# Gated cross-attention with layer norms, then a ternary-weight gated feed-forward block

A Trainium2 kernel in raw Bass, and a series of changes to it. Each change is traced through the code, then its result is given.

The kernel gives each engine its own instruction queue and orders them with counting semaphores; PE, ACT, DVE and Pool each run a prologue, a loop and a tail. The first part takes up one batch element per `step` and carries it through the next steps: projections, scores, softmax, values, a norm and an output projection added into `x2`. Beside it the three feed-forward matrices are made ternary, quarter by quarter: SP loads a quarter into `stage`, ACT sums magnitudes while using `wq` as scratch, Pool rounds in `stage`, and DVE's `weight_clip` writes the clipped values into `wq` and counts them in `wq_done`. The second part runs 16 row tiles through `up`, `silu`, `hmul`, quantization, `turn_h` and `down`. Eight PSUM banks are shared by both parts, so before a matmul overwrites a bank, PE has to know through semaphores that the bank's last reader has finished.

## The inputs

The reference program's inputs, by name, type and shape:

~~~text
x: float32 [8, 256, 512]
ctx_2048: float32 [8, 256, 512]
g_xattn: float32 [1]
g_ffn: float32 [1]
L0_xattn_theta_w: float32 [128, 256]
L0_xattn_theta_b: float32 [128]
L0_xattn_phi_w: float32 [128, 256]
L0_xattn_phi_b: float32 [128]
L0_xattn_g_w: float32 [128, 256]
L0_xattn_g_b: float32 [128]
L0_xattn_ln_gamma: float32 [128, 512]
L0_xattn_ln_beta: float32 [128, 512]
L0_xattn_out_w: float32 [256, 128]
L0_xattn_out_b: float32 [256]
L0_ffn_w1: float32 [2048, 512]
L0_ffn_w2: float32 [2048, 512]
L0_ffn_w3: float32 [512, 2048]
~~~

## The kernel

This version passes the check below. Parts that the changes do not touch are left out, as marked.

~~~python
from contextlib import ExitStack
import concourse.bass as bass
from concourse import mybir
F32 = mybir.dt.float32
BF16 = mybir.dt.bfloat16
F32R = mybir.dt.float32r
ALU = mybir.AluOpType
ACT = mybir.ActivationFunctionType
AX_X = mybir.AxisListType.X
P = 128
ROUND = 1.5 * 2.0 ** 23
LN_EPS = 1e-5
RMS_EPS = 1e-6
QUANT_EPS = 1e-5
QMAX = 127.0
def wait_apart(eng, sem, value, passed):
    eng.wait_ge(sem, value)
    eng.sem_inc(passed, 1)
class Tally:
    def __init__(self, sem):
        self.sem, self.n, self.moved = sem, 0, 0
    def inc(self, ins):
        ins.then_inc(self.sem, 1)
        self.n += 1
    def value(self):
        return self.moved + self.n
    def wait(self, eng):
        eng.wait_ge(self.sem, self.value())
    def enter(self, turns, per_turn):
        self.moved, self.start, self.per_turn = turns * per_turn, self.n, per_turn
# ... lines 31 to 34 left out
def gated_cross_attention_bitffn(nc, x, ctx_in, gates_in, biases_in, theta_wt, phi_wt, g_wt, gamma, beta, out_wt, w1t, w2t, w3t,
                                 out):
    B, D, T = x.shape
    L = theta_wt.shape[1]
    FF = w1t.shape[1]
    DH = D // P
    TC = T // P
    NT = B * DH
    KI = T // P
    KF = FF // P
    FC = FF // 512
    WCOLS = KI * FF
    WCH = WCOLS // 4
    WAB = WCOLS // 8
# ... lines 49 to 54 left out
    with ExitStack() as ctx:
        def sb(name, shape, dt=F32):
            return ctx.enter_context(nc.sbuf_tensor(name, shape, dt))
        def ps(name, shape, dt=F32):
            return ctx.enter_context(nc.psum_tensor(name, shape, dt))
        def sem(name):
            return ctx.enter_context(nc.semaphore(name))
# ... lines 62 to 121 left out
        junk = stage[:, S1 + 8 * T:S1 + 9 * T]
        banks = [ps(f"bank{n}", [P, 512]) for n in range(8)]
        b_th, b_ph, b_gt = banks[0], banks[1], banks[2]
        b_sc = [banks[0], banks[1], banks[3], banks[4]]
        b_pt = banks[5:7]
        b_at = [banks[3], banks[4]]
        b_st = banks[7]
        b_u1 = [banks[0], banks[2]]
        b_u2 = [banks[1], banks[3]]
        b_first = [(banks[0], banks[1]), (banks[0], banks[1]), (banks[5], banks[6]), (banks[0], banks[1])]
        b_hT = [banks[4], banks[5]]
        b_dn = banks[6]
        b_xT = banks[7]
        (consts_loaded, ident_made, gates_ready, xvar_ready, xrstd_ready, xn_ready, xc_made, proj_done, th_ready,
         ph_ready, g_ready, sc_done, smax_ready, exp_done, rsum_ready, pnorm_ready, pT_done, pT_ready,
         tx_done, lmean_ready, mu_done, dev_ready, var_done, txvar_ready, txrstd_ready, gam_done,
         hn_ready, z_ready, out_done, x2_ready, wabs_done, wpart_ready, wtot_done, winv_ready, wround_done,
         wq_done) = [sem(n) for n in (
            "consts_loaded", "ident_made", "gates_ready", "xvar_ready", "xrstd_ready", "xn_ready", "xc_made",
# ... lines 141 to 151 left out
            "fvar_ready", "y_ready", "frstd_ready", "fms_ready", "fr_ready", "fqs_ready", "xq_ready", "xt_done", "xT_ready",
            "up1_done", "up2_done", "sil_done", "hm_done", "sq_done", "hms_ready", "hr_ready", "qs_ready",
            "hq_ready", "hT_done", "hTa_ready", "hTb_ready", "dn_done", "xo_ready")]
        xo_free = [sem(f"xo_free{k}") for k in range(2)]
        dve_chain, pool_chain = sem("dve_chain"), sem("pool_chain")
        s12_ready = sem("s12_ready")
        xnm_ready = sem("xnm_ready")
        waits_passed = sem("waits_passed")
        last_hq_ready = sem("last_hq_ready")
        thl_ready, phl_ready = sem("thl_ready"), sem("phl_ready")
        NSMALL, NPROJ, NCONST = 2, 3, 3
        block = ctx.enter_context(nc.Block())
        @block.sync
        def _(sp):
            def load_batch(b):
                s = b % 2
                if b >= 2:
                    sp.wait_ge(xc_made, 2 * (b - 1))
                    sp.wait_ge(xn_ready, 2 * (b - 1))
# ... lines 171 to 173 left out
            def load_weight(k, quarters=range(4)):
                n = w_views[k].shape[1] // 4
                for c in quarters:
                    if k >= 1:
                        sp.wait_ge(w_loaded[c], 16 * k)
                    if k == 2:
                        sp.wait_ge(wq_done, c + 1)
                    dst = stage[:, (k % 2) * WCOLS + c * WCH:(k % 2) * WCOLS + (c + 1) * WCH]
                    sp.dma_start(dst.rearrange("p (k f) -> p k f", k=n), w_views[k][:, n * c:n * (c + 1), :])\
# ... lines 183 to 186 left out
            for dst, src in ((gam[:, :], gamma), (bet[:, :], beta), (out_w[:, :], out_wt)):
                sp.dma_start(dst, src).then_inc(consts_loaded, 16)
            load_batch(1)
            load_weight(0)
# ... lines 191 to 208 left out
        def _(pool):
# ... lines 210 to 232 left out
            def weight_round(k, chunks):
                for c in chunks:
                    if c == 0:
                        wait_apart(pool, winv_ready, k + 1, waits_passed)
                    src = stage[:, (k % 2) * WCOLS + c * WCH:(k % 2) * WCOLS + (c + 1) * WCH]
                    nc.gpsimd.tensor_scalar(src, src, winv[:, 0:1], ROUND, ALU.mult, ALU.add).then_inc(wround_done, 1)
# ... lines 239 to 242 left out
            def tx_root(i):
                inv_root(tsc[:, 5:6], tsc[:, 4:5], txvar_ready, i + 1, txrstd_ready)
            def normalise(i, chunks):
                if chunks[0] == 0:
                    wait_apart(pool, rsum_ready, i + 1, waits_passed)
                for c in chunks:
                    nc.gpsimd.tensor_scalar(prob[:, c], prob[:, c], rsum[:, c:c + 1], 1.0, ALU.mult, ALU.mult)\
                        .then_inc(pnorm_ready, 1)
            def step(i, s, turn, before=True, weight=None):
                inv_root(xrs[:, :], xve[:, :], xvar_ready, i + 2, xrstd_ready)
                if weight is not None and s == 1:
                    weight_round(weight, (0, 1))
                pool.wait_ge(xrstd_ready, i + 2)
                wait_apart(pool, proj_done, 3 * i + 3, waits_passed)
                x_norm(i + 1, 1 - s)
                if weight is not None and s == 0:
                    weight_round(weight, (2, 3))
                if before:
                    residual(i + 1, 1 - s, turn + s)
                normalise(i, (0,))
                if before:
                    tx_root(i - 1)
                normalise(i, (1, 2, 3))
                if not before:
                    residual(i + 1, 1 - s, turn + s)
# ... lines 268 to 289 left out
            def root_h(t):
                inv_root(hsc[:, 3:4], hsc[:, 2:3], hms_ready, t + 1, hr_ready)
            def hidden_quant(t, k, last=False):
# ... lines 293 to 296 left out
                for half in halves:
                    part = h_sb[k][:, half * FF // 2:(half + 1) * FF // 2]
                    nc.gpsimd.tensor_scalar(part, part, hsc[:, 5:6], ROUND, ALU.mult, ALU.add).then_inc(pool_chain, 1)
                    link.n += 1
                for half in halves:
                    wait_apart(pool, pool_chain, link.value() - (len(halves) - 1 - half), waits_passed)
                    nc.gpsimd.tensor_scalar(hq[:, half * FF // 2:(half + 1) * FF // 2],
                                            h_sb[k][:, half * FF // 2:(half + 1) * FF // 2], -ROUND, 1.0,
                                            ALU.add, ALU.mult).then_inc(hq_ready, 1)
            def pair(u, last=False):
                if not last:
                    prep_root(u + 1)
# ... lines 309 to 320 left out
                inv_root(fsc[:, 3], fsc[:, 2], fms_ready, u + 1, fr_ready)
            prep_root(0)
            prep_root_square(0)
            weight_round(B // 2 - 2, (0,))
            prep_quant(0)
            weight_round(B // 2 - 2, (1,))
            tx_root(B - 2)
            normalise(B - 1, range(TC))
            weight_round(B // 2 - 2, (2, 3))
            pair(0)
            with pool.Fori(1, NT // 2 - 1) as u:
                link.enter(u - 1, 6)
                pair(u)
                link.leave(NT // 2 - 2)
            pair(NT // 2 - 1, last=True)
        @block.scalar
        def _(act):
            for dst, src in ((theta_w, theta_wt), (phi_w, phi_wt), (g_w, g_wt)):
                act.dma_start(dst[:, :, :], src.rearrange("(h p) l -> p h l", p=P)).then_inc(proj_w_loaded, 16)
            act.dma_start(biases[:, :], biases_in).then_inc(small_loaded, 16)
            act.dma_start(gates[:, :], gates_in.rearrange("(a n) -> a n", a=1).to_broadcast([P, 2]))\
# ... lines 342 to 344 left out
            def weight_abs(k, c):
                if c % 2 == 0:
                    act.wait_ge(w_loaded[c // 2], 16 * (k + 1))
                if c == 0:
                    if not (isinstance(k, int) and k == 0):
                        wait_apart(act, wpart_ready, k, waits_passed)
                src = stage[:, bass.ds((k % 2) * WCOLS + c * WAB, WAB)]
                nc.scalar.activation(wq[:, bass.ds(k * WCOLS + c * WAB, WAB)], src, ACT.Abs,
                                     accum_out=wsum[:, c:c + 1]).then_inc(wabs_done, 1)
            def center(u, k):
                wait_apart(act, fvar_ready, 2 * u + 2, waits_passed)
                if not (isinstance(u, int) and u == 0):
                    wait_apart(act, xq_ready, u, waits_passed)
                nc.scalar.activation(y_sb[:, k], x2[:, bass.ds((2 * u + k) * T, T)], ACT.Identity,
                                     bias=fsc[:, 12, k:k + 1]).then_inc(y_ready, 1)
            def evac_x(u, bank=b_xT):
                act.wait_ge(xt_done, u + 1)
                nc.scalar.copy(xT, bank[:, :].bitcast(BF16)).then_inc(xT_ready, 1)
            def relu(i):
                act.wait_ge(hn_ready, i + 1)
                nc.scalar.activation(hn[:, :], hn[:, :], ACT.Relu).then_inc(z_ready, 1)
            def evac_p(i, chunks):
                for c in chunks:
                    act.wait_ge(pT_done, 4 * i + c + 1)
                    nc.scalar.copy(probT[:, c], b_pt[c % 2][:, :]).then_inc(pT_ready, 1)
            def i_is_last(i):
                return isinstance(i, int) and i == B - 1
            def step(i, s, before=True, older=True, weight=None):
                half = 4 * (1 - s)
                def piece(n):
                    if weight is not None:
                        weight_abs(weight, half + n)
                act.wait_ge(proj_done, 3 * i + 1)
                nc.scalar.activation(th[:, 0], b_th[:, :], ACT.Identity, bias=biases[:, 0:1]).then_inc(th_ready, 1)
                piece(0)
                act.wait_ge(proj_done, 3 * i + 2)
                nc.scalar.activation(ph[:, 0], b_ph[:, :], ACT.Identity, bias=biases[:, 1:2]).then_inc(ph_ready, 1)
                if older:
                    relu(i - 2)
                act.wait_ge(proj_done, 3 * i + 3)
                nc.scalar.copy(gs[:, s], b_gt[:, :]).then_inc(g_ready, 1)
                piece(1)
                if i_is_last(i):
                    center(0, 0)
                    center(0, 1)
                if before:
                    evac_p(i - 1, (0, 1))
                piece(2)
                if before:
                    evac_p(i - 1, (2, 3))
                if i_is_last(i):
                    evac_x(0, banks[5])
                piece(3)
                for c in range(TC):
                    if c == 0 and not (isinstance(i, int) and i == 0):
                        act.wait_ge(rsum_ready, i)
                    act.wait_ge(smax_ready, 4 * i + c + 1)
                    nc.scalar.activation(prob[:, c], b_sc[c][:, :], ACT.Exp, bias=nmax[:, c:c + 1],
                                         accum_out=esum[:, c:c + 1]).then_inc(exp_done, 1)
            step(0, 0, before=False, older=False)
            step(1, 1, older=False, weight=0)
# ... lines 406 to 409 left out
            step(B - 1, 1)
            def silu(t, k, c, u):
                if c == 0 and k == 0:
                    act.wait_ge(s12_ready, 2 * u + 2)
                act.wait_ge(up1_done, 4 * t + c + 1)
                bank = b_first[c][0] if isinstance(t, int) and t == 0 else b_u1[c % 2]
                nc.scalar.activation(sil[:, c % 2], bank[:, :], ACT.Silu, scale=s12[:, 0, k:k + 1])\
                    .then_inc(sil_done, 1)
            def square(t, k, c):
                act.wait_ge(hm_done, 4 * t + c + 1)
                if c == 0 and not (isinstance(t, int) and t == 0):
                    act.wait_ge(hms_ready, t)
                if c > 0:
                    act.wait_ge(sq_done, 4 * t + c)
                nc.scalar.activation(junk, h_sb[k][:, c * 512:(c + 1) * 512], ACT.Square,
                                     accum_out=ssq[:, c:c + 1]).then_inc(sq_done, 1)
            def evac_h(t):
                for half, ready in enumerate((hTa_ready, hTb_ready)):
                    act.wait_ge(hT_done, 2 * t + 1 + half)
                    nc.scalar.copy(hT_sb[:, half * FF // 2:(half + 1) * FF // 2], b_hT[half][:, :].bitcast(BF16))\
                        .then_inc(ready, 1)
            def tile(t, k, u, before=True, prep=True):
                silu(t, k, 0, u)
                silu(t, k, 1, u)
                square(t, k, 0)
                silu(t, k, 2, u)
                square(t, k, 1)
                if before:
                    evac_h(t - 1)
                silu(t, k, 3, u)
                square(t, k, 2)
                square(t, k, 3)
                if k == 0 and prep:
                    center(u + 1, 0)
                    center(u + 1, 1)
                if k == 1 and prep:
                    evac_x(u + 1)
            silu(0, 0, 0, 0)
            relu(B - 2)
            square(0, 0, 0)
            evac_p(B - 1, range(TC))
            silu(0, 0, 1, 0)
            square(0, 0, 1)
            silu(0, 0, 2, 0)
            square(0, 0, 2)
            silu(0, 0, 3, 0)
            relu(B - 1)
            square(0, 0, 3)
            center(1, 0)
            center(1, 1)
            tile(1, 1, 0)
            with act.Fori(1, NT // 2 - 1) as u:
                tile(2 * u, 0, u)
                tile(2 * u + 1, 1, u)
            tile(NT - 2, 0, NT // 2 - 1, prep=False)
            tile(NT - 1, 1, NT // 2 - 1, prep=False)
            evac_h(NT - 1)
        @block.vector
        def _(dve):
            link = Tally(dve_chain)
            V = nc.vector
            def x_stats(b, s, turn):
                dve.wait_ge(x_loaded[s], 16 * turn)
                for o in range(DH):
                    link.inc(V.bn_stats(xst[:, o], x_sb[:, s, o]))
            def x_mean(b):
                wait_apart(dve, dve_chain, link.value(), waits_passed)
                for o in range(DH):
                    link.inc(V.bn_aggr(xmv[:, o], xst[:, o]))
                link.wait(dve)
                if not (isinstance(b, int) and b == 0):
                    dve.wait_ge(xn_ready, 2 * b)
                V.tensor_scalar(xnm[:, :], xmv[:, :, 0], -1.0, None, ALU.mult).then_inc(xnm_ready, 1)
                V.tensor_scalar(xve[:, :], xmv[:, :, 1], LN_EPS, None, ALU.add).then_inc(xvar_ready, 1)
            def row_max(i, c):
                dve.wait_ge(sc_done, 4 * i + c + 1)
                V.tensor_reduce(nmax[:, c:c + 1], b_sc[c][:, :], AX_X, ALU.max, negate=True)\
                    .then_inc(smax_ready, 1)
            def weight_scale(k):
                dve.wait_ge(wtot_done, k + 1)
                link.inc(V.tensor_scalar(wmt[:, :], b_st[:, 4:5], 1.0 / WCOLS, QUANT_EPS, ALU.mult, ALU.max))
                link.wait(dve)
                V.tensor_copy(wmean[:, bass.ds(k, 1)], wmt[:, :])
                V.reciprocal(winv[:, :], wmt[:, :]).then_inc(winv_ready, 1)
            def weight_clip(k, c):
                dve.wait_ge(wround_done, 4 * k + c + 1)
                dst = wq[:, bass.ds(k * WCOLS + c * WCH, WCH)]
                src = stage[:, bass.ds((k % 2) * WCOLS + c * WCH, WCH)]
                link.inc(V.tensor_scalar(dst, src, ROUND, 1.0, ALU.subtract, ALU.min))
                link.wait(dve)
                V.tensor_scalar(dst, dst, -1.0, None, ALU.max).then_inc(wq_done, 1)
# ... lines 501 to 504 left out
            def low_parts(i):
                low_part(i, th, b_th, 0, th_ready, thl_ready)
                low_part(i, ph, b_ph, 1, ph_ready, phl_ready)
            def weight_part(k):
                dve.wait_ge(wabs_done, 8 * k + 8)
                V.tensor_reduce(wpart[:, :], wsum[:, :], AX_X, ALU.add).then_inc(wpart_ready, 1)
            def tx_var(i):
                dve.wait_ge(var_done, i + 1)
                V.tensor_scalar(tsc[:, 4:5], b_st[:, 1:2], LN_EPS, None, ALU.add).then_inc(txvar_ready, 1)
            def tx_norm(i):
                dve.wait_ge(txrstd_ready, i + 1)
                dve.wait_ge(gam_done, i + 1)
                V.scalar_tensor_tensor(hn[:, :], hn[:, :], tsc[:, 5:6], bet[:, :], ALU.mult, ALU.add)\
                    .then_inc(hn_ready, 1)
            def add_out(i):
                for o in range(DH):
                    dve.wait_ge(out_done, 2 * i + o + 1)
                    dve.wait_ge(xc_made, 2 * i + o + 1)
                    at = x2[:, bass.ds((2 * i + o) * T, T)]
                    V.scalar_tensor_tensor(at, b_at[o][:, :], tg[:, 0:1], at, ALU.mult, ALU.add).then_inc(x2_ready, 1)
            def tx_mean(i):
                dve.wait_ge(tx_done, i + 1)
                link.inc(V.bn_stats(tst[:, :], b_gt[:, :]))
                wait_apart(dve, dve_chain, link.value(), waits_passed)
                link.inc(V.bn_aggr(tmv[:, :], tst[:, :]))
                link.wait(dve)
                V.tensor_tensor(tsc[:, 0:1], tmv[:, 0:1], biases[:, 2:3], ALU.add).then_inc(lmean_ready, 1)
            def tx_dev(i):
                dve.wait_ge(mu_done, i + 1)
                link.inc(V.tensor_tensor(tsc[:, 1:2], biases[:, 2:3], b_st[:, 0:1], ALU.subtract))
                link.wait(dve)
                link.inc(V.tensor_tensor(tsc[:, 2:3], tmv[:, 0:1], tsc[:, 1:2], ALU.add))
                link.wait(dve)
                V.scalar_tensor_tensor(tsc[:, 3:4], tsc[:, 2:3], tsc[:, 2:3], tmv[:, 1:2], ALU.mult, ALU.add)\
                    .then_inc(dev_ready, 1)
            def tx_gamma(i):
                if not (isinstance(i, int) and i == 0):
                    dve.wait_ge(out_done, 2 * i)
                V.scalar_tensor_tensor(hn[:, :], b_gt[:, :], tsc[:, 1:2], gam[:, :], ALU.add, ALU.mult)\
                    .then_inc(gam_done, 1)
            def sum_inverse(i):
                dve.wait_ge(exp_done, 4 * i + 4)
                V.reciprocal(rsum[:, :], esum[:, :]).then_inc(rsum_ready, 1)
            def step(i, s, turn, before=True, older=True, weight=None):
                if weight is not None and s == 1:
                    weight_part(weight)
                x_stats(i + 1, 1 - s, turn + s)
                if older:
                    tx_norm(i - 2)
                x_mean(i + 1)
                low_parts(i)
                if weight is not None and s == 1:
                    weight_scale(weight)
                if older:
                    add_out(i - 2)
                if weight is not None:
                    for c in ((2, 3), (0, 1))[s]:
                        weight_clip(weight, c)
                if before:
                    tx_mean(i - 1)
                row_max(i, 0)
                if before:
                    tx_dev(i - 1)
                row_max(i, 1)
                row_max(i, 2)
                row_max(i, 3)
                if before:
                    tx_var(i - 1)
                    tx_gamma(i - 1)
                sum_inverse(i)
            x_stats(0, 0, 1)
            x_mean(0)
            step(0, 0, 1, before=False, older=False)
            dve.wait_ge(gates_ready, 1)
            dve.wait_ge(consts_loaded, 16 * NCONST)
            step(1, 1, 1, older=False)
            step(2, 0, 2)
            PER = 4 * 2 + 4 * 2 + 1 + 4
            with dve.Fori(2, B // 2) as j:
                link.enter(j - 2, PER)
# ... lines 585 to 587 left out
            def fix_factors():
                dve.wait_ge(winv_ready, 3)
                link.inc(V.tensor_scalar(fk[:, :], wmean[:, :], 1.0 / QMAX, None, ALU.mult))
                link.wait(dve)
                link.inc(V.tensor_scalar(fk[:, 2:3], fk[:, 2:3], tg[:, 1:2], None, ALU.mult))
                link.wait(dve)
            def x2_tile(t):
                return x2[:, bass.ds(t * T, T)]
            def row_stats(u, k):
                link.inc(V.bn_stats(fst[:, k], x2_tile(2 * u + k)))
            def prep_mean(u):
                wait_apart(dve, dve_chain, link.value(), waits_passed)
                for k in range(2):
                    link.inc(V.bn_aggr(fmv[:, k], fst[:, k]))
                link.wait(dve)
                V.tensor_scalar(fsc[:, 12], fmv[:, :, 0], -1.0, None, ALU.mult).then_inc(fvar_ready, 1)
                V.tensor_scalar(fsc[:, 0], fmv[:, :, 1], LN_EPS, None, ALU.add).then_inc(fvar_ready, 1)
            def prep_square(u):
                dve.wait_ge(frstd_ready, u + 1)
                link.inc(V.tensor_tensor(fsc[:, 4], fmv[:, :, 1], fsc[:, 1], ALU.mult))
                link.wait(dve)
                link.inc(V.tensor_tensor(fsc[:, 5], fsc[:, 4], fsc[:, 1], ALU.mult))
                link.wait(dve)
                V.tensor_scalar(fsc[:, 2], fsc[:, 5], RMS_EPS, None, ALU.add).then_inc(fms_ready, 1)
            def prep_max(u, k):
                dve.wait_ge(y_ready, 2 * u + 1 + k)
                link.inc(V.tensor_reduce(fsc[:, 6, k:k + 1], y_sb[:, k], AX_X, ALU.max, apply_absolute_value=True))
            def prep_scale(u, n):
                if n == 0:
                    dve.wait_ge(fr_ready, u + 1)
                else:
                    link.wait(dve)
                if n == 0:
                    link.inc(V.tensor_tensor(fsc[:, 7], fsc[:, 1], fsc[:, 3], ALU.mult))
                elif n == 1:
                    link.inc(V.tensor_tensor(fsc[:, 8], fsc[:, 6], fsc[:, 7], ALU.mult))
                elif n == 2:
                    link.inc(V.tensor_scalar(fsc[:, 9], fsc[:, 8], QUANT_EPS, None, ALU.max))
                elif n == 3:
                    link.inc(V.reciprocal(fsc[:, 10], fsc[:, 9]))
                else:
                    V.scalar_tensor_tensor(fsc[:, 11], fsc[:, 10], QMAX, fsc[:, 7], ALU.mult, ALU.mult)\
                        .then_inc(fqs_ready, 1)
            def set_scales(u):
                V.tensor_scalar(s12[:, 0], fsc[:, 9], fk[:, 0:1], None, ALU.mult).then_inc(s12_ready, 1)
                V.tensor_scalar(s12[:, 1], fsc[:, 9], fk[:, 1:2], None, ALU.mult).then_inc(s12_ready, 1)
                dve.wait_ge(s12_ready, 2 * u + 2)
            def hmul(t, k, c):
                dve.wait_ge(up2_done, 4 * t + c + 1)
                dve.wait_ge(sil_done, 4 * t + c + 1)
                if c == 0 and not (isinstance(t, int) and t < 2):
                    dve.wait_ge(hq_ready, 2 * (t - 1))
                bank = b_first[c][1] if isinstance(t, int) and t == 0 else b_u2[c % 2]
                V.scalar_tensor_tensor(h_sb[k][:, c * 512:(c + 1) * 512], bank[:, :], s12[:, 1, k:k + 1],
                                       sil[:, c % 2], ALU.mult, ALU.mult).then_inc(hm_done, 1)
            def absmax(t, k, c):
                dve.wait_ge(hm_done, 4 * t + c + 1)
                link.inc(V.tensor_reduce(m4[:, c:c + 1], h_sb[k][:, c * 512:(c + 1) * 512], AX_X, ALU.max,
                                         apply_absolute_value=True))
            def mean_square(t):
                dve.wait_ge(sq_done, 4 * t + 4)
                link.inc(V.tensor_reduce(hsc[:, 1:2], ssq[:, :], AX_X, ALU.add))
                link.wait(dve)
                V.tensor_scalar(hsc[:, 2:3], hsc[:, 1:2], 1.0 / FF, RMS_EPS, ALU.mult, ALU.add).then_inc(hms_ready, 1)
            def hidden_scale(t, k):
                link.inc(V.tensor_reduce(hsc[:, 0:1], m4[:, :], AX_X, ALU.max))
                mean_square(t)
                dve.wait_ge(hr_ready, t + 1)
                link.inc(V.tensor_scalar(hsc[:, 4:5], hsc[:, 0:1], hsc[:, 3:4], QUANT_EPS, ALU.mult, ALU.max))
                link.wait(dve)
                link.inc(V.reciprocal(hsc[:, 6:7], hsc[:, 4:5]))
                link.wait(dve)
                V.scalar_tensor_tensor(hsc[:, 5:6], hsc[:, 6:7], QMAX, hsc[:, 3:4], ALU.mult, ALU.mult)\
                    .then_inc(qs_ready, 1)
                link.inc(V.tensor_scalar(dq[:, k:k + 1], hsc[:, 4:5], fk[:, 2:3], None, ALU.mult))
                link.wait(dve)
            def down(t, k, u):
                dve.wait_ge(dn_done, t + 1)
                dve.wait_ge(xo_free[k], 16 * (u + 1))
                V.scalar_tensor_tensor(xo[:, k], b_dn[:, :], dq[:, k:k + 1], x2_tile(t), ALU.mult, ALU.add)\
                    .then_inc(xo_ready, 1)
            def tile(t, k, u, down_before=True, prep=True):
                even, odd = k == 0 and prep, k == 1 and prep
                hmul(t, k, 0)
                if odd:
                    prep_max(u + 1, 1)
                if even:
                    row_stats(u + 1, 0)
                hmul(t, k, 1)
                if even:
                    row_stats(u + 1, 1)
                if odd:
                    prep_scale(u + 1, 1)
                absmax(t, k, 0)
                if odd:
                    prep_scale(u + 1, 2)
                    prep_scale(u + 1, 3)
                hmul(t, k, 2)
                if odd:
                    prep_scale(u + 1, 4)
                if even:
                    prep_mean(u + 1)
                if down_before:
                    down(t - 2, k, u - 1)
                absmax(t, k, 1)
                hmul(t, k, 3)
                if even:
                    prep_square(u + 1)
                absmax(t, k, 2)
                absmax(t, k, 3)
                link.wait(dve)
                hidden_scale(t, k)
                if odd:
                    set_scales(u + 1)
                if even:
                    prep_scale(u + 1, 0)
                    prep_max(u + 1, 0)
            weight_part(B // 2 - 2)
            row_stats(0, 0)
            row_stats(0, 1)
            prep_mean(0)
            tx_norm(B - 3)
            low_parts(B - 1)
            prep_square(0)
            weight_scale(B // 2 - 2)
            add_out(B - 3)
            fix_factors()
            prep_max(0, 0)
            prep_max(0, 1)
            for n in range(5):
                prep_scale(0, n)
            set_scales(0)
            weight_clip(B // 2 - 2, 0)
            tx_mean(B - 2)
            row_max(B - 1, 0)
            tx_dev(B - 2)
            row_max(B - 1, 1)
            row_max(B - 1, 2)
            row_max(B - 1, 3)
            tx_var(B - 2)
            tx_gamma(B - 2)
            sum_inverse(B - 1)
            tx_norm(B - 2)
            weight_clip(B // 2 - 2, 1)
            hmul(0, 0, 0)
            absmax(0, 0, 0)
            add_out(B - 2)
            row_stats(1, 0)
            row_stats(1, 1)
            prep_mean(1)
            weight_clip(B // 2 - 2, 2)
            tx_mean(B - 1)
            hmul(0, 0, 1)
            tx_dev(B - 1)
            tx_gamma(B - 1)
            absmax(0, 0, 1)
            tx_var(B - 1)
            hmul(0, 0, 2)
            tx_norm(B - 1)
            weight_clip(B // 2 - 2, 3)
            absmax(0, 0, 2)
            hmul(0, 0, 3)
            prep_square(1)
            absmax(0, 0, 3)
            add_out(B - 1)
            link.wait(dve)
            hidden_scale(0, 0)
            prep_scale(1, 0)
            prep_max(1, 0)
            tile(1, 1, 0, down_before=False)
            FPER = 2 * (4 + 5) + 4 + 2 + 2 + 4
            with dve.Fori(1, NT // 2 - 1) as u:
                link.enter(u - 1, FPER)
                tile(2 * u, 0, u)
                tile(2 * u + 1, 1, u)
                link.leave(NT // 2 - 2)
            tile(NT - 2, 0, NT // 2 - 1, prep=False)
            tile(NT - 1, 1, NT // 2 - 1, prep=False)
            last_half = h_sb[1][:, FF // 2:]
            link.inc(V.tensor_scalar(last_half, last_half, hsc[:, 5:6], ROUND, ALU.mult, ALU.add))
            link.wait(dve)
            dve.wait_ge(hT_done, 2 * NT - 2)
            V.tensor_scalar(hq[:, FF // 2:], last_half, -ROUND, 1.0, ALU.add, ALU.mult).then_inc(last_hq_ready, 1)
            down(NT - 2, 0, NT // 2 - 1)
            down(NT - 1, 1, NT // 2 - 1)
        @block.tensor
        def _(pe):
            mm, tr = nc.tensor.matmul, nc.tensor.transpose
            def static_zero(i):
                return isinstance(i, int) and i == 0
            def project(i, s, turn):
                if static_zero(i):
                    pe.wait_ge(proj_w_loaded, 16 * NPROJ)
                pe.wait_ge(c_loaded[s], 16 * turn)
                if not static_zero(i):
                    pe.wait_ge(exp_done, 4 * i - 3)
                for h in range(DH):
                    last = mm(b_th[:, :], theta_w[:, h], c_sb[:, s, h], start=h == 0, stop=h == DH - 1)
                last.then_inc(proj_done, 1)
                if not static_zero(i):
                    pe.wait_ge(exp_done, 4 * i - 2)
                pe.wait_ge(xn_ready, 2 * i + 2)
                for h in range(DH):
# ... lines 791 to 797 left out
                    for h in range(DH):
                        last = mm(b_gt[:, c * P:(c + 1) * P], xn[:, h, c * P:(c + 1) * P], g_w[:, h],
                                  start=h == 0, stop=h == DH - 1)
                last.then_inc(proj_done, 1)
            def out_proj(i, halves, last=False):
                if static_zero(i) and halves[0] == 0:
                    pe.wait_ge(consts_loaded, 16 * NCONST)
                if last and halves[0] == 0:
                    pe.wait_ge(x2_ready, 2 * i)
                elif halves[0] == 0:
                    pe.wait_ge(exp_done, 4 * i + 8)
                pe.wait_ge(z_ready, i + 1)
                for o in halves:
                    mm(b_at[o][:, :], out_w[:, o * P:(o + 1) * P], hn[:, :], start=True, stop=True).then_inc(out_done, 1)
            def values(i, s, out_half=None, last=False):
                if static_zero(i):
                    pe.wait_ge(ident_made, 7)
                pe.wait_ge(pnorm_ready, 4 * i + 4)
                def contract(c):
                    pe.wait_ge(pT_ready, 4 * i + c + 1)
                    if c == 0 and not last:
                        pe.wait_ge(g_ready, i + 2)
                    return mm(b_gt[:, :], gs[:, s, c * P:(c + 1) * P], probT[:, c], start=c == 0, stop=c == TC - 1)
                for c in range(TC):
                    if c >= 2 or not static_zero(i):
                        pe.wait_ge(pT_ready, 4 * i + c - 1)
                    for tc in range(TC):
                        last_tr = tr(b_pt[c % 2][:, tc * P:(tc + 1) * P], prob[:, tc, c * P:(c + 1) * P], ident[:, :])
                    last_tr.then_inc(pT_done, 1)
                    if c < DH and out_half is not None:
                        out_half(i - 1, (c,))
                    if c >= 1:
                        contract(c - 1)
                contract(TC - 1).then_inc(tx_done, 1)
            def mean_mm(i):
                pe.wait_ge(lmean_ready, i + 1)
                if not static_zero(i):
                    pe.wait_ge(txvar_ready, i)
                mm(b_st[:, 0:1], avg[:, :], tsc[:, 0:1], start=True, stop=True).then_inc(mu_done, 1)
            def var_mm(i):
                pe.wait_ge(dev_ready, i + 1)
                mm(b_st[:, 1:2], avg[:, :], tsc[:, 3:4], start=True, stop=True).then_inc(var_done, 1)
# ... lines 840 to 846 left out
            def step(i, s, turn, before=True, older=True, weight=None):
                project(i, s, turn)
                if weight is not None and s == 1:
                    pe.wait_ge(wpart_ready, weight + 1)
                    pe.wait_ge(txvar_ready, i - 1)
                    mm(b_st[:, 4:5], avg[:, :], wpart[:, :], start=True, stop=True).then_inc(wtot_done, 1)
                if before:
                    values(i - 1, 1 - s, out_proj if older else None)
                for c in range(TC):
                    if c == 2 and isinstance(i, int) and i == B - 1:
                        turn_x(0, b_pt[0])
                    if c == 0:
                        pe.wait_ge(thl_ready, i + 1)
                        pe.wait_ge(phl_ready, i + 1)
                    if c >= 2 and older:
                        pe.wait_ge(x2_ready, 2 * i + c - 5)
                    elif c >= 2 and before:
                        pe.wait_ge(exp_done, 4 * i + c - 3)
                    for n, (a, b) in enumerate(((0, 0), (0, 1), (1, 0))):
                        last = mm(b_sc[c][:, :], th[:, a, c * P:(c + 1) * P], ph[:, b], start=n == 0, stop=n == 2)
                    last.then_inc(sc_done, 1)
                    if c == 1 and before:
                        if weight is not None and s == 1:
                            pe.wait_ge(winv_ready, weight + 1)
                        mean_mm(i - 1)
                if before:
                    var_mm(i - 1)
# ... lines 874 to 877 left out
                step(2 * j + 1, 1, j + 1, weight=j - 1)
            step(B - 2, 0, B // 2)
            step(B - 1, 1, B // 2, weight=B // 2 - 2)
            def up(t, k, c):
                first = static_zero(t)
                if first and c == 0:
                    pe.wait_ge(exp_done, 4 * B - 2)
                    pe.wait_ge(xT_ready, 1)
                    pe.wait_ge(wq_done, 8)
                elif first and c == 2:
                    pe.wait_ge(pT_ready, 4 * B)
                elif first:
                    pe.wait_ge(hm_done, (c + 1) // 2)
                elif isinstance(t, int) and t == 1 and c == 0:
                    pe.wait_ge(hm_done, 4)
                elif isinstance(t, int) and t == 1 and c == 1:
                    pe.wait_ge(x2_ready, NT)
                    pe.wait_ge(gam_done, B)
                else:
                    pe.wait_ge(hm_done, 4 * t + c - 1)
                pair = b_first[c] if first else (b_u1[c % 2], b_u2[c % 2])
                for w, (bank, done) in enumerate(zip(pair, (up1_done, up2_done))):
                    for q in range(KI):
                        at = w * WCOLS + q * FF + c * 512
                        last = mm(bank[:, :], xT[:, (k * KI + q) * P:(k * KI + q + 1) * P], wq[:, at:at + 512],
                                  start=q == 0, stop=q == KI - 1)
                    last.then_inc(done, 1)
            def turn_h(t):
                for half in range(2):
                    if isinstance(t, int) and t == NT - 1 and half == 1:
                        pe.wait_ge(last_hq_ready, 1)
                    else:
                        pe.wait_ge(hq_ready, 2 * t + half + 1)
                    if not static_zero(t):
                        pe.wait_ge((hTa_ready, hTb_ready)[half], t)
                    for n in range(KF // 2):
                        at = (half * KF // 2 + n) * P
                        last = tr(b_hT[half][:, :].bitcast(BF16)[:, n * P:(n + 1) * P], hq[:, at:at + P], identb[:, :])
                    last.then_inc(hT_done, 1)
            def down(t, turn=None):
                if not static_zero(t):
                    pe.wait_ge(xo_ready, t)
                else:
                    pe.wait_ge(wq_done, 12)
                for q in range(KF):
                    if q == KF // 2 and turn is not None:
                        turn_x(turn)
                    if q % (KF // 2) == 0:
                        pe.wait_ge((hTa_ready, hTb_ready)[q // (KF // 2)], t + 1)
                    at = 2 * WCOLS + q * T
                    last = mm(b_dn[:, :], hT_sb[:, q * P:(q + 1) * P], wq[:, at:at + T], start=q == 0, stop=q == KF - 1)
                last.then_inc(dn_done, 1)
            def tile(t, k, u, before=True, prep=True):
                if k == 0:
                    pe.wait_ge(xT_ready, u + 1)
                for c in range(FC):
                    if c == 3 and before:
                        turn_h(t - 1)
                    up(t, k, c)
                if before:
                    down(t - 1, u + 1 if k == 1 and prep else None)
            up(0, 0, 0)
            pe.wait_ge(xT_ready, 1)
            values(B - 1, 1, out_proj, last=True)
            up(0, 0, 1)
            mean_mm(B - 1)
            up(0, 0, 2)
            var_mm(B - 1)
            up(0, 0, 3)
            out_proj(B - 1, (0, 1), last=True)
            tile(1, 1, 0)
            with pe.Fori(1, NT // 2 - 1) as u:
                tile(2 * u, 0, u)
                tile(2 * u + 1, 1, u)
            tile(NT - 2, 0, NT // 2 - 1)
            tile(NT - 1, 1, NT // 2 - 1, prep=False)
            turn_h(NT - 1)
            down(NT - 1)
def kernel(**inputs):
    import numpy as np
# ... lines 958 to 974 left out
    args = [nc.dram_tensor(f"{name}_dram", a.shape, mybir.dt.from_np(a.dtype), kind="ExternalInput").ap()
            for name, a in arrays.items()]
    out = nc.dram_tensor("out_dram", arrays["x"].shape, F32, kind="ExternalOutput").ap()
# ... lines 978 to 981 left out
~~~

## The check

Each version is built for the chip and then run in the instruction-level simulator with its race detector on. The run must end, and the outputs must be finite and agree with the reference within bounds. A version can fail by a data race (a PSUM bank conflict among them), a semaphore race, a deadlock, NaN or inf, wrong values, a read of memory that it has not written, or a refusal by the build. The simulator fills memory that was never written with NaN and refuses most reads of bytes that still belong to an earlier tile.

## Change 1, to the kernel above

~~~diff
--- before.py
+++ after.py
@@ -128,7 +128,7 @@
         b_st = banks[7]
         b_u1 = [banks[0], banks[2]]
         b_u2 = [banks[1], banks[3]]
-        b_first = [(banks[0], banks[1]), (banks[0], banks[1]), (banks[5], banks[6]), (banks[0], banks[1])]
+        b_first = [(banks[0], banks[1]), (banks[3], banks[4]), (banks[0], banks[1]), (banks[5], banks[6])]
         b_hT = [banks[4], banks[5]]
         b_dn = banks[6]
         b_xT = banks[7]
@@ -446,10 +446,11 @@
                     evac_x(u + 1)
             silu(0, 0, 0, 0)
             relu(B - 2)
+            silu(0, 0, 1, 0)
             square(0, 0, 0)
-            evac_p(B - 1, range(TC))
-            silu(0, 0, 1, 0)
+            evac_p(B - 1, (0, 1))
             square(0, 0, 1)
+            evac_p(B - 1, (2, 3))
             silu(0, 0, 2, 0)
             square(0, 0, 2)
             silu(0, 0, 3, 0)
@@ -548,18 +549,22 @@
             def step(i, s, turn, before=True, older=True, weight=None):
                 if weight is not None and s == 1:
                     weight_part(weight)
-                x_stats(i + 1, 1 - s, turn + s)
+                if s == 0 or not older:
+                    x_stats(i + 1, 1 - s, turn + s)
                 if older:
                     tx_norm(i - 2)
+                if s == 1 and older:
+                    x_stats(i + 1, 1 - s, turn + s)
                 x_mean(i + 1)
                 low_parts(i)
+                if weight is not None and s == 0:
+                    weight_clip(weight, 1)
                 if weight is not None and s == 1:
                     weight_scale(weight)
                 if older:
                     add_out(i - 2)
                 if weight is not None:
-                    for c in ((2, 3), (0, 1))[s]:
-                        weight_clip(weight, c)
+                    weight_clip(weight, (2, 0)[s])
                 if before:
                     tx_mean(i - 1)
                 row_max(i, 0)
@@ -572,6 +577,8 @@
                     tx_var(i - 1)
                     tx_gamma(i - 1)
                 sum_inverse(i)
+                if weight is not None and s == 0:
+                    weight_clip(weight, 3)
             x_stats(0, 0, 1)
             x_mean(0)
             step(0, 0, 1, before=False, older=False)
@@ -728,27 +735,26 @@
             tx_gamma(B - 2)
             sum_inverse(B - 1)
             tx_norm(B - 2)
-            weight_clip(B // 2 - 2, 1)
             hmul(0, 0, 0)
+            hmul(0, 0, 1)
             absmax(0, 0, 0)
+            absmax(0, 0, 1)
             add_out(B - 2)
+            weight_clip(B // 2 - 2, 2)
             row_stats(1, 0)
             row_stats(1, 1)
             prep_mean(1)
-            weight_clip(B // 2 - 2, 2)
             tx_mean(B - 1)
-            hmul(0, 0, 1)
             tx_dev(B - 1)
+            hmul(0, 0, 2)
             tx_gamma(B - 1)
-            absmax(0, 0, 1)
             tx_var(B - 1)
-            hmul(0, 0, 2)
+            hmul(0, 0, 3)
             tx_norm(B - 1)
+            absmax(0, 0, 2)
+            absmax(0, 0, 3)
             weight_clip(B // 2 - 2, 3)
-            absmax(0, 0, 2)
-            hmul(0, 0, 3)
             prep_square(1)
-            absmax(0, 0, 3)
             add_out(B - 1)
             link.wait(dve)
             hidden_scale(0, 0)
@@ -804,6 +810,8 @@
                     pe.wait_ge(consts_loaded, 16 * NCONST)
                 if last and halves[0] == 0:
                     pe.wait_ge(x2_ready, 2 * i)
+                elif isinstance(i, int) and i == B - 2 and halves[0] == 0:
+                    pe.wait_ge(hm_done, 2)
                 elif halves[0] == 0:
                     pe.wait_ge(exp_done, 4 * i + 8)
                 pe.wait_ge(z_ready, i + 1)
@@ -884,12 +892,14 @@
                     pe.wait_ge(exp_done, 4 * B - 2)
                     pe.wait_ge(xT_ready, 1)
                     pe.wait_ge(wq_done, 8)
+                elif first and c == 1:
+                    pe.wait_ge(exp_done, 4 * B)
                 elif first and c == 2:
+                    pe.wait_ge(hm_done, 1)
+                elif first:
                     pe.wait_ge(pT_ready, 4 * B)
-                elif first:
-                    pe.wait_ge(hm_done, (c + 1) // 2)
                 elif isinstance(t, int) and t == 1 and c == 0:
-                    pe.wait_ge(hm_done, 4)
+                    pe.wait_ge(hm_done, 3)
                 elif isinstance(t, int) and t == 1 and c == 1:
                     pe.wait_ge(x2_ready, NT)
                     pe.wait_ge(gam_done, B)
@@ -927,25 +937,26 @@
                     at = 2 * WCOLS + q * T
                     last = mm(b_dn[:, :], hT_sb[:, q * P:(q + 1) * P], wq[:, at:at + T], start=q == 0, stop=q == KF - 1)
                 last.then_inc(dn_done, 1)
-            def tile(t, k, u, before=True, prep=True):
+            def tile(t, k, u, before=True, prep=True, first=0):
                 if k == 0:
                     pe.wait_ge(xT_ready, u + 1)
-                for c in range(FC):
+                for c in range(first, FC):
                     if c == 3 and before:
                         turn_h(t - 1)
                     up(t, k, c)
                 if before:
                     down(t - 1, u + 1 if k == 1 and prep else None)
             up(0, 0, 0)
+            up(0, 0, 1)
             pe.wait_ge(xT_ready, 1)
             values(B - 1, 1, out_proj, last=True)
-            up(0, 0, 1)
+            up(0, 0, 2)
             mean_mm(B - 1)
-            up(0, 0, 2)
+            up(0, 0, 3)
             var_mm(B - 1)
-            up(0, 0, 3)
+            up(1, 1, 0)
             out_proj(B - 1, (0, 1), last=True)
-            tile(1, 1, 0)
+            tile(1, 1, 0, first=1)
             with pe.Fori(1, NT // 2 - 1) as u:
                 tile(2 * u, 0, u)
                 tile(2 * u + 1, 1, u)
~~~

The change starts the first tile's second chunk before `values(B - 1, ...)`, reassigns the `b_first` banks, adjusts the matching waits, and rearranges the `weight_clip` calls in `step` and in the tail. Two things are to be checked: whether `out_proj` for `B - 2` overwrites `banks[3]` and `banks[4]` only after their last readers finish, and whether the tail's `weight_clip` calls bring `wq_done` to the 12 that `down` awaits.

`b_first[1]` is now `(banks[3], banks[4])`, the two banks of `b_at`. Chunk 1 of the first tile is read there by `silu(0, 0, 1, 0)` and `hmul(0, 0, 1)`. `hmul` waits for `sil_done` at 2 before it reads, and its own increment brings `hm_done` to 2. `out_proj` for `B - 2` has `pe.wait_ge(hm_done, 2)` ahead of both halves, so both readers have finished.

Each `weight_clip` adds one to `wq_done`. In `step` a matrix gets quarter 0 at `s == 1` and quarters 1, 2 and 3 at `s == 0`, which makes 8 for two matrices. The tail calls quarters 0, 2 and 3, because the line for quarter 1 is deleted. The count ends at 11.

PE meets `pe.wait_ge(wq_done, 12)` in `down(0)`, after eight increments of `up2_done`. DVE finishes `tile(1, 1, 0, ...)` and waits in `hmul(2, 0, 0)` for `up2_done` at 9, which PE issues behind `down(0)`. ACT waits in `evac_x(1)` for the `turn_x` inside that same `down`. DVE's remaining tiles call no clip, so nothing can move.

Verdict: it deadlocks.

Result: the version deadlocked.

~~~text
DeadlockException: Deadlock detected!
simulate(): machine quiescent with 7 timeline(s) still parked — deadlock:
  The program has branches, so an instruction said to be still to come may never run.
  Core 0: PE is stuck at I-2700 (EventSemaphore, just before kernel.py:938): wq_done (Sem135) is 11 and must be >= 12. Everything found on this core that adds to it has run; DVE I-1689 (TensorScalarPtr, kernel.py:501) is the last in program order.
  Core 0: ACT is stuck at I-917 (TensorCopy, kernel.py:362): xt_done (Sem153) is 1 and must be >= 2. PE I-2717 (Matmult, kernel.py:853) would add 1, but comes 16 instructions after I-2700, where PE is stuck; 1 more instruction would add to it.
[cut]
~~~

## Change 2, to the kernel above

~~~diff
--- before.py
+++ after.py
@@ -128,7 +128,7 @@
         b_st = banks[7]
         b_u1 = [banks[0], banks[2]]
         b_u2 = [banks[1], banks[3]]
-        b_first = [(banks[0], banks[1]), (banks[0], banks[1]), (banks[5], banks[6]), (banks[0], banks[1])]
+        b_first = [(banks[0], banks[1]), (banks[3], banks[4]), (banks[0], banks[1]), (banks[5], banks[6])]
         b_hT = [banks[4], banks[5]]
         b_dn = banks[6]
         b_xT = banks[7]
@@ -446,10 +446,11 @@
                     evac_x(u + 1)
             silu(0, 0, 0, 0)
             relu(B - 2)
+            silu(0, 0, 1, 0)
             square(0, 0, 0)
-            evac_p(B - 1, range(TC))
-            silu(0, 0, 1, 0)
+            evac_p(B - 1, (0, 1))
             square(0, 0, 1)
+            evac_p(B - 1, (2, 3))
             silu(0, 0, 2, 0)
             square(0, 0, 2)
             silu(0, 0, 3, 0)
@@ -548,18 +549,22 @@
             def step(i, s, turn, before=True, older=True, weight=None):
                 if weight is not None and s == 1:
                     weight_part(weight)
-                x_stats(i + 1, 1 - s, turn + s)
+                if s == 0 or not older:
+                    x_stats(i + 1, 1 - s, turn + s)
                 if older:
                     tx_norm(i - 2)
+                if s == 1 and older:
+                    x_stats(i + 1, 1 - s, turn + s)
                 x_mean(i + 1)
                 low_parts(i)
+                if weight is not None and s == 0:
+                    weight_clip(weight, 1)
                 if weight is not None and s == 1:
                     weight_scale(weight)
                 if older:
                     add_out(i - 2)
                 if weight is not None:
-                    for c in ((2, 3), (0, 1))[s]:
-                        weight_clip(weight, c)
+                    weight_clip(weight, (2, 0)[s])
                 if before:
                     tx_mean(i - 1)
                 row_max(i, 0)
@@ -572,6 +577,8 @@
                     tx_var(i - 1)
                     tx_gamma(i - 1)
                 sum_inverse(i)
+                if weight is not None and s == 0:
+                    weight_clip(weight, 3)
             x_stats(0, 0, 1)
             x_mean(0)
             step(0, 0, 1, before=False, older=False)
@@ -730,25 +737,25 @@
             tx_norm(B - 2)
             weight_clip(B // 2 - 2, 1)
             hmul(0, 0, 0)
+            hmul(0, 0, 1)
             absmax(0, 0, 0)
+            absmax(0, 0, 1)
             add_out(B - 2)
+            weight_clip(B // 2 - 2, 2)
             row_stats(1, 0)
             row_stats(1, 1)
             prep_mean(1)
-            weight_clip(B // 2 - 2, 2)
             tx_mean(B - 1)
-            hmul(0, 0, 1)
             tx_dev(B - 1)
+            hmul(0, 0, 2)
             tx_gamma(B - 1)
-            absmax(0, 0, 1)
             tx_var(B - 1)
-            hmul(0, 0, 2)
+            hmul(0, 0, 3)
             tx_norm(B - 1)
+            absmax(0, 0, 2)
+            absmax(0, 0, 3)
             weight_clip(B // 2 - 2, 3)
-            absmax(0, 0, 2)
-            hmul(0, 0, 3)
             prep_square(1)
-            absmax(0, 0, 3)
             add_out(B - 1)
             link.wait(dve)
             hidden_scale(0, 0)
@@ -804,6 +811,8 @@
                     pe.wait_ge(consts_loaded, 16 * NCONST)
                 if last and halves[0] == 0:
                     pe.wait_ge(x2_ready, 2 * i)
+                elif isinstance(i, int) and i == B - 2 and halves[0] == 0:
+                    pe.wait_ge(hm_done, 2)
                 elif halves[0] == 0:
                     pe.wait_ge(exp_done, 4 * i + 8)
                 pe.wait_ge(z_ready, i + 1)
@@ -884,12 +893,14 @@
                     pe.wait_ge(exp_done, 4 * B - 2)
                     pe.wait_ge(xT_ready, 1)
                     pe.wait_ge(wq_done, 8)
+                elif first and c == 1:
+                    pe.wait_ge(exp_done, 4 * B)
                 elif first and c == 2:
+                    pe.wait_ge(hm_done, 1)
+                elif first:
                     pe.wait_ge(pT_ready, 4 * B)
-                elif first:
-                    pe.wait_ge(hm_done, (c + 1) // 2)
                 elif isinstance(t, int) and t == 1 and c == 0:
-                    pe.wait_ge(hm_done, 4)
+                    pe.wait_ge(hm_done, 3)
                 elif isinstance(t, int) and t == 1 and c == 1:
                     pe.wait_ge(x2_ready, NT)
                     pe.wait_ge(gam_done, B)
@@ -927,25 +938,26 @@
                     at = 2 * WCOLS + q * T
                     last = mm(b_dn[:, :], hT_sb[:, q * P:(q + 1) * P], wq[:, at:at + T], start=q == 0, stop=q == KF - 1)
                 last.then_inc(dn_done, 1)
-            def tile(t, k, u, before=True, prep=True):
+            def tile(t, k, u, before=True, prep=True, first=0):
                 if k == 0:
                     pe.wait_ge(xT_ready, u + 1)
-                for c in range(FC):
+                for c in range(first, FC):
                     if c == 3 and before:
                         turn_h(t - 1)
                     up(t, k, c)
                 if before:
                     down(t - 1, u + 1 if k == 1 and prep else None)
             up(0, 0, 0)
+            up(0, 0, 1)
             pe.wait_ge(xT_ready, 1)
             values(B - 1, 1, out_proj, last=True)
-            up(0, 0, 1)
+            up(0, 0, 2)
             mean_mm(B - 1)
-            up(0, 0, 2)
+            up(0, 0, 3)
             var_mm(B - 1)
-            up(0, 0, 3)
+            up(1, 1, 0)
             out_proj(B - 1, (0, 1), last=True)
-            tile(1, 1, 0)
+            tile(1, 1, 0, first=1)
             with pe.Fori(1, NT // 2 - 1) as u:
                 tile(2 * u, 0, u)
                 tile(2 * u + 1, 1, u)
~~~

The change runs the first tile's `up`, `silu` and `hmul` calls earlier on reassigned `b_first` banks, with new waits to match, and spreads the `weight_clip` calls in `step`. Two things are to be checked: whether each new wait in `up` and `out_proj` covers the last reader of the bank to be overwritten, and whether the reordered queues of the engines contain no circular wait around `values(B - 1, ...)`.

`up(0, 0, 1)` overwrites `banks[3]` and `banks[4]`, last used as `b_sc[2]` and `b_sc[3]`. It awaits `exp_done` at 32, and each Exp awaits `smax_ready`, so `row_max` has read them too. `hmul` awaits `sil_done` before reading, so its `hm_done` increment covers both readers of its chunk. Count 1 frees `banks[0]` and `banks[1]` for `up(0, 0, 2)`, 2 frees `banks[3]` and `banks[4]` for `out_proj`, and 3 frees the first pair for `up(1, 1, 0)`. `pT_ready` at 32 shows `banks[5]` and `banks[6]` copied out for `up(0, 0, 3)`. PE writes these two again after `turn_h(0)` has met `hq_ready` 2, which follows `hidden_scale(0, 0)` and so all four `hmul` calls. The two slots of `sil` stay safe as well: `up(0, 0, 2)` follows `hm_done` 1, and `up(0, 0, 3)` stands behind the `hm_done` 2 of `out_proj`.

`out_proj` inside `values(B - 1, ...)` needs `hm_done` 2 and `z_ready` 7. DVE issues `tx_norm(B - 2)` and both `hmul` calls before `add_out(B - 2)`. ACT issues `relu(B - 2)` and both `silu` calls before any `square`. None awaits `values(B - 1, ...)`. The squares ahead of `evac_p` need `hm_done` 1 and 2, so `contract` gets `probT`. `tx_mean(B - 1)` awaits `tx_done`, `tx_dev` awaits `mean_mm`, and `hmul(0, 0, 2)` precedes `tx_var`. Each of these waits points at earlier work, so no circle forms. In `step` the quarters are still clipped in the order 0, 1, 2, 3, four to a matrix, so the counts of `wq_done` keep their meaning.

Verdict: it passes the check.

Result: the version passed the check.

## Change 3, on top of change 2

~~~diff
--- before.py
+++ after.py
@@ -741,7 +741,7 @@
             absmax(0, 0, 0)
             absmax(0, 0, 1)
             add_out(B - 2)
-            weight_clip(B // 2 - 2, 2)
+            weight_clip(B // 2 - 2, 1)
             row_stats(1, 0)
             row_stats(1, 1)
             prep_mean(1)
~~~

The change gives the `weight_clip` call between `add_out(B - 2)` and `row_stats(1, 0)` the quarter argument 1 in place of 2. Two things are to be checked: whether `stage` still holds the rounded values of the quarter which this call reads, and whether every quarter of the third matrix in `wq` holds clipped values once `down` passes its wait for `wq_done` at 12.

`B // 2 - 2` is 2, so `k % 2` is 0 and the altered call reads `stage` columns 2048 to 4095. It awaits `wround_done` at 10, the count that `weight_round(B // 2 - 2, (1,))` brings. The tail's earlier call for quarter 1 has already read those columns and written the matching columns of `wq`. This call's destination is quarter 1 again, so whatever it reads, it supplies nothing for quarter 2.

The tail's calls now name quarters 0, 1, 1 and 3. Each adds one, so `wq_done` still goes from 8 to 12 and `down` passes its wait. That count says how many calls have ended, not which quarters they wrote.

Quarter 2 is `wq` columns `2 * WCOLS + 4096` to `2 * WCOLS + 6143`. `weight_abs` stored its `ACT.Abs` output there for `c` of 4 and 5, and no tail call replaces it. `down` multiplies these columns at `q` of 8 to 11. Four of its sixteen products use unsigned, unrounded magnitudes instead of -1, 0 or 1, which gives finite but wrong sums.

Verdict: it gives wrong values.

Result: the version gave wrong values.

~~~text
output 0 (8, 256, 512): relative error 2.111e-01 (under 2e-2 is asked for); farthest at (3, 220, 138): 0.30526766180992126 for 1.9201147556304932
~~~

## Change 4, on top of change 2

~~~diff
--- before.py
+++ after.py
@@ -754,7 +754,7 @@
             tx_norm(B - 1)
             absmax(0, 0, 2)
             absmax(0, 0, 3)
-            weight_clip(B // 2 - 2, 3)
+            weight_clip(B // 2 - 2, 2)
             prep_square(1)
             add_out(B - 1)
             link.wait(dve)
~~~

The change gives the `weight_clip` call just before `prep_square(1)` the quarter argument 2 in place of 3. Two things are to be checked: whether the tail's calls together write all four quarters of the third matrix in `wq` that `down` multiplies by, and whether the `wround_done` value awaited by this call covers the rounding of the `stage` quarter it reads.

`B // 2 - 2` is 2, the third matrix. The tail's `weight_clip` calls now name quarters 0, 1, 2 and 2, and each adds one to `wq_done`, which goes from 8 to 12. `down` passes `pe.wait_ge(wq_done, 12)`, because the count does not tell quarters apart. Quarter 3 is `wq` columns `2 * WCOLS + 6144` to `2 * WCOLS + 8191`. `weight_abs` left its `ACT.Abs` output there for `c` of 6 and 7, and no call in the tail writes over it.

The altered call awaits `wround_done` at 4 * 2 + 2 + 1 = 11. Pool rounds this matrix in the order 0, 1, 2, 3. The Trainium skill's "GPSIMD Engine Reference" says that an instruction completes when all eight cores are done with it, and each core takes its instructions in order. The eleventh increment therefore covers quarter 2, and this read is sound.

The first place decides. `down` multiplies quarter 3 at `q` of 12 to 15, so four of sixteen products take unsigned, unrounded magnitudes where ternary values belong, and the output is wrong.

Verdict: it gives wrong values.

Result: the version gave wrong values.

~~~text
output 0 (8, 256, 512): relative error 2.148e-01 (under 2e-2 is asked for); farthest at (6, 5, 188): -0.7418441772460938 for -2.2672698497772217
~~~

## Change 5, on top of change 2

~~~diff
--- before.py
+++ after.py
@@ -158,6 +158,7 @@
         xnm_ready = sem("xnm_ready")
         waits_passed = sem("waits_passed")
         last_hq_ready = sem("last_hq_ready")
+        wclip_done = sem("wclip_done")
         thl_ready, phl_ready = sem("thl_ready"), sem("phl_ready")
         NSMALL, NPROJ, NCONST = 2, 3, 3
         block = ctx.enter_context(nc.Block())
@@ -327,6 +328,13 @@
             tx_root(B - 2)
             normalise(B - 1, range(TC))
             weight_round(B // 2 - 2, (2, 3))
+            for c in (2, 3):
+                dst = wq[:, 2 * WCOLS + c * WCH:2 * WCOLS + (c + 1) * WCH]
+                wait_apart(pool, wround_done, 4 * 2 + c + 1, waits_passed)
+                nc.gpsimd.tensor_scalar(dst, stage[:, c * WCH:(c + 1) * WCH], -ROUND, 1.0, ALU.add, ALU.min)\
+                    .then_inc(wclip_done, 1)
+                wait_apart(pool, wclip_done, 2 * (c - 2) + 1, waits_passed)
+                nc.gpsimd.tensor_scalar(dst, dst, 1.0, -1.0, ALU.mult, ALU.max).then_inc(wclip_done, 1)
             pair(0)
             with pool.Fori(1, NT // 2 - 1) as u:
                 link.enter(u - 1, 6)
@@ -381,9 +389,12 @@
                 nc.scalar.activation(ph[:, 0], b_ph[:, :], ACT.Identity, bias=biases[:, 1:2]).then_inc(ph_ready, 1)
                 if older:
                     relu(i - 2)
+                if not older:
+                    piece(1)
                 act.wait_ge(proj_done, 3 * i + 3)
                 nc.scalar.copy(gs[:, s], b_gt[:, :]).then_inc(g_ready, 1)
-                piece(1)
+                if older:
+                    piece(1)
                 if i_is_last(i):
                     center(0, 0)
                     center(0, 1)
@@ -428,8 +439,9 @@
                     act.wait_ge(hT_done, 2 * t + 1 + half)
                     nc.scalar.copy(hT_sb[:, half * FF // 2:(half + 1) * FF // 2], b_hT[half][:, :].bitcast(BF16))\
                         .then_inc(ready, 1)
-            def tile(t, k, u, before=True, prep=True):
-                silu(t, k, 0, u)
+            def tile(t, k, u, before=True, prep=True, first=0):
+                if first == 0:
+                    silu(t, k, 0, u)
                 silu(t, k, 1, u)
                 square(t, k, 0)
                 silu(t, k, 2, u)
@@ -456,9 +468,10 @@
             silu(0, 0, 3, 0)
             relu(B - 1)
             square(0, 0, 3)
+            silu(1, 1, 0, 0)
             center(1, 0)
             center(1, 1)
-            tile(1, 1, 0)
+            tile(1, 1, 0, first=1)
             with act.Fori(1, NT // 2 - 1) as u:
                 tile(2 * u, 0, u)
                 tile(2 * u + 1, 1, u)
@@ -657,6 +670,7 @@
                 link.wait(dve)
                 V.tensor_scalar(hsc[:, 2:3], hsc[:, 1:2], 1.0 / FF, RMS_EPS, ALU.mult, ALU.add).then_inc(hms_ready, 1)
             def hidden_scale(t, k):
+                link.wait(dve)
                 link.inc(V.tensor_reduce(hsc[:, 0:1], m4[:, :], AX_X, ALU.max))
                 mean_square(t)
                 dve.wait_ge(hr_ready, t + 1)
@@ -673,9 +687,10 @@
                 dve.wait_ge(xo_free[k], 16 * (u + 1))
                 V.scalar_tensor_tensor(xo[:, k], b_dn[:, :], dq[:, k:k + 1], x2_tile(t), ALU.mult, ALU.add)\
                     .then_inc(xo_ready, 1)
-            def tile(t, k, u, down_before=True, prep=True):
+            def tile(t, k, u, down_before=True, prep=True, first=0):
                 even, odd = k == 0 and prep, k == 1 and prep
-                hmul(t, k, 0)
+                if first == 0:
+                    hmul(t, k, 0)
                 if odd:
                     prep_max(u + 1, 1)
                 if even:
@@ -702,7 +717,6 @@
                     prep_square(u + 1)
                 absmax(t, k, 2)
                 absmax(t, k, 3)
-                link.wait(dve)
                 hidden_scale(t, k)
                 if odd:
                     set_scales(u + 1)
@@ -710,10 +724,10 @@
                     prep_scale(u + 1, 0)
                     prep_max(u + 1, 0)
             weight_part(B // 2 - 2)
+            tx_norm(B - 3)
             row_stats(0, 0)
             row_stats(0, 1)
             prep_mean(0)
-            tx_norm(B - 3)
             low_parts(B - 1)
             prep_square(0)
             weight_scale(B // 2 - 2)
@@ -724,7 +738,6 @@
             for n in range(5):
                 prep_scale(0, n)
             set_scales(0)
-            weight_clip(B // 2 - 2, 0)
             tx_mean(B - 2)
             row_max(B - 1, 0)
             tx_dev(B - 2)
@@ -735,13 +748,13 @@
             tx_gamma(B - 2)
             sum_inverse(B - 1)
             tx_norm(B - 2)
-            weight_clip(B // 2 - 2, 1)
+            weight_clip(B // 2 - 2, 0)
             hmul(0, 0, 0)
             hmul(0, 0, 1)
             absmax(0, 0, 0)
             absmax(0, 0, 1)
             add_out(B - 2)
-            weight_clip(B // 2 - 2, 2)
+            weight_clip(B // 2 - 2, 1)
             row_stats(1, 0)
             row_stats(1, 1)
             prep_mean(1)
~~~

The change adds GpSimd clipping of quarters 2 and 3 of the third matrix, counted by `wclip_done`, alters the tail's `weight_clip` calls, and moves several scalar and vector calls. Two things are to be checked: whether the remaining `weight_clip` calls bring `wq_done` to the 12 that `down` awaits, and whether the GpSimd writes to `wq` are ordered against every other access to those quarters.

Only `weight_clip` adds to `wq_done`, one per call. The first two matrices bring 8. In the tail the old call for quarter 0 is deleted, the next two now name quarters 0 and 1, and the call for quarter 3 stays. That is three calls, so the count ends at 11. Pool's clips add to `wclip_done` instead.

PE reaches `pe.wait_ge(wq_done, 12)` in `down(0)`, within `tile(1, 1, 0)`, with `up2_done` at 8. DVE has issued all its clips and waits in `hmul(2, 0, 0)` for `up2_done` at 9, which PE issues behind `down(0)`. ACT waits in `evac_x(1)` for the `turn_x` inside that `down`. DVE's remaining tiles call no clip, so nothing can move.

Pool's first write of each quarter awaits `wround_done` at 11 or 12, and its second awaits `wclip_done` at 1 or 3. `weight_round` began after `winv_ready` 3, behind `wabs_done` 24, so ACT's scratch writes are past. DVE's remaining call for quarter 3 writes columns that Pool also writes; `tx_norm(B - 1)` ahead of it awaits `txrstd_ready` 8, which the printed tail leaves to `pair(0)`, behind Pool's clips. `down` waits for DVE's count and not for `wclip_done`, but its reads stand behind the wait that is never met, so the deadlock comes first.

Verdict: it deadlocks.

Result: the version deadlocked.

~~~text
DeadlockException: Deadlock detected!
simulate(): machine quiescent with 7 timeline(s) still parked — deadlock:
  The program has branches, so an instruction said to be still to come may never run.
  Core 0: PE is stuck at I-2713 (EventSemaphore, just before kernel.py:952): wq_done (Sem135) is 11 and must be >= 12. Everything found on this core that adds to it has run; DVE I-1701 (TensorScalarPtr, kernel.py:514) is the last in program order.
  Core 0: SP is stuck at I-3152 (FusedRegOps, just before kernel.py:203): xo_ready (Sem168) is 0 and must be >= 1. DVE I-1850 (TensorScalarPtr, kernel.py:688) would add 1, but comes 23 instructions after I-1792, where DVE is stuck; 5 more instructions would add to it.
[cut]
~~~
